# A change to a kernel

A Trainium2 kernel in Tile. Each change is traced through the code before it is run; then its result is given, and at the end why.

## The inputs

The reference program's inputs, by name, type and shape:

~~~text
L0_attn_x: float32 [1, 2048, 512]
L0_attn_w_qkv: float32 [1536, 512]
L0_attn_b_qkv: float32 [1536]
L0_attn_w_out: float32 [512, 512]
L0_attn_b_out: float32 [512]
L0_ffn_gate_W_packed: int32 [4096, 256]
L0_ffn_gate_scales: float32 [4096, 16]
L0_ffn_up_W_packed: int32 [4096, 256]
L0_ffn_up_scales: float32 [4096, 16]
L0_ffn_down_W_packed: int32 [512, 2048]
L0_ffn_down_scales: float32 [512, 128]
~~~

## The kernel

This version passes the check below.

~~~python
import math
from contextlib import ExitStack
import concourse.bass as bass
import concourse.tile as tile
from concourse import mybir
from concourse.masks import make_identity
from concourse._compat import with_exitstack
F32 = mybir.dt.float32
F16 = mybir.dt.float16
BF16 = mybir.dt.bfloat16
U32 = mybir.dt.uint32
I32 = mybir.dt.int32
AF = mybir.ActivationFunctionType
ALU = mybir.AluOpType
AX = mybir.AxisListType
P = 128
S = 2048
D = 512
H = 16
HD = 32
NT = S // P
NB = S // 512
NG = 8
NPAIR = H // 2
NQ = H // 4
EPS = 1e-5
STARTS = (0, 4, 12, 24)
MASKED = -1e30
@with_exitstack
def macaron_kernel(ctx: ExitStack, tc: tile.TileContext, x, packed, scales, wqk, bqk, wv, bv, wo, bo, out):
    nc = tc.nc
    PSUM = bass.MemoryType.PSUM
    const = ctx.enter_context(tc.tile_pool(name="const", bufs=1))
    res = ctx.enter_context(tc.tile_pool(name="res", bufs=1))
    small = ctx.enter_context(tc.tile_pool(name="small", bufs=2))
    store = ctx.enter_context(tc.tile_pool(name="store", bufs=1, space=bass.MemoryType.DRAM))
    ps_one = ctx.enter_context(tc.tile_pool(name="ps_one", bufs=7, space=PSUM))
    ps_acc = ctx.enter_context(tc.tile_pool(name="ps_acc", bufs=1, space=PSUM))
    xpair = [res.tile([P, 2, D], F32, tag=f"x{t}", name=f"x{t}") for t in range(NT // 2)]
    xs = [xpair[t // 2][:, t % 2, :] for t in range(NT)]
    def load_x(tb):
        for t in range(4 * tb, 4 * tb + 4):
            nc.sync.dma_start(out=xs[t], in_=x[t * P : (t + 1) * P, :])
    load_x(0)
    ident = const.tile([P, P], F32, tag="ident", name="ident")
    make_identity(nc, ident)
    eps = const.tile([P, 1], F32, tag="eps", name="eps")
    nc.gpsimd.memset(eps, EPS)
    ones_b = const.tile([P, P], BF16, tag="ones_b", name="ones_b")
    nc.gpsimd.memset(ones_b, 1.0)
    identb = const.tile([P, P], BF16, tag="identb", name="identb")
    make_identity(nc, identb)
    mask_f = const.tile([P, P], F32, tag="mask_f", name="mask_f")
    nc.gpsimd.memset(mask_f, 0.0)
    nc.gpsimd.affine_select(
        out=mask_f, in_=mask_f, compare_op=ALU.is_ge, fill=MASKED, base=0, pattern=[[-1, P]], channel_multiplier=1
    )
    mask_b = const.tile([P, P], BF16, tag="mask_b", name="mask_b")
    nc.gpsimd.tensor_copy(mask_b, mask_f)
    def norm_steps(phase, tb, t_out, temp, on_act=False):
        nm = f"{phase}_{tb}"
        mv = small.tile([P, 4, 2], F32, tag="mv", name=f"mv_{nm}")
        rstd = small.tile([P, 4], F32, tag="rstd", name=f"rstd_{nm}")
        nbias = small.tile([P, 4], F32, tag="nbias", name=f"nbias_{nm}")
        def moments(i):
            st = small.tile([P, 6], F32, tag="st", name=f"st_{nm}_{i}")
            nc.vector.bn_stats(out=st, in_=xs[4 * tb + i])
            nc.vector.bn_aggr(out=mv[:, i, :], in_=st)
        def stats(i):
            moments(i)
            moments(i + 1)
            if i == 2:
                nc.scalar.activation(rstd, mv[:, :, 1], AF.Sqrt, bias=eps)
                nc.vector.reciprocal(rstd, rstd)
                if on_act:
                    nc.vector.scalar_tensor_tensor(nbias, mv[:, :, 0], -1.0, rstd, ALU.mult, ALU.mult)
        xn = [None] * 4
        def normalize(i):
            xn[i] = temp(f"xn_{nm}_{i}")
            if on_act:
                nc.scalar.activation(xn[i], xs[4 * tb + i], AF.Identity, bias=nbias[:, i : i + 1], scale=rstd[:, i : i + 1])
            else:
                nc.vector.tensor_scalar(
                    xn[i], xs[4 * tb + i], mv[:, i, 0:1], rstd[:, i : i + 1], ALU.subtract, ALU.mult
                )
        def transpose(i):
            xnv = xn[i].rearrange("t (jc p b) -> t jc b p", jc=2, b=2)
            pt = ps_one.tile([P, 4, P], F32, tag="one", name=f"pt_{nm}_{i}")
            for k in range(4):
                nc.tensor.transpose(pt[:, k, :], xnv[:, k // 2, k % 2, :], ident)
            nc.scalar.copy(t_out[:, :, i * P : (i + 1) * P], pt)
        steps = [lambda i=i: stats(i) for i in (0, 2)]
        for i in range(5):
            if i < 4:
                steps.append(lambda i=i: normalize(i))
            if i > 0:
                steps.append(lambda i=i: transpose(i - 1))
        return steps
    def x_transposed(phase, tb):
        return res.tile([P, 4, 512], F32, tag=f"xT{tb}", name=f"xT_{phase}_{tb}")
    kept = {}
    def ffn(phase, finish, behind, ready=()):
        with tc.tile_pool(name=f"w{phase}", bufs=1) as wp, tc.tile_pool(name=f"dq{phase}", bufs=1) as dq, tc.tile_pool(
            name=f"act{phase}", bufs=1
        ) as ap:
            def load_codes(m, g, h):
                nm = f"{phase}_{m}_{g}_{h}"
                pk = dq.tile([P, 512], I32, tag="pk", name=f"pk_{nm}", bufs=2)
                sc = dq.tile([P, 512], F32, tag="sc", name=f"sc_{nm}", bufs=2)
                if m < 2:
                    cols = slice(256 * h, 256 * h + 256)
                    nc.sync.dma_start(out=pk.rearrange("p (c n) -> p c n", c=2), in_=packed[m][g][:, :, cols])
                    for c in range(2):
                        nc.sync.dma_start(
                            out=sc[:, bass.ts(c, 256)],
                            in_=scales[m][g, c][:, cols].unsqueeze(1).to_broadcast([8, 16, 256]),
                        )
                else:
                    nc.sync.dma_start(out=pk, in_=packed[m][g][:, h, :])
                    nc.sync.dma_start(out=sc, in_=scales[m][g, h].unsqueeze(1).to_broadcast([8, 16, 512]))
                return pk, sc
            def dequant_steps(m, g, h, pk, sc, dest):
                nm = f"{phase}_{m}_{g}_{h}"
                w = pk.bitcast(U32)
                mag = dq.tile([P, 512], U32, tag="mag", name=f"mag_{nm}")
                val = dq.tile([P, 512, 2], F16, tag="val", name=f"val_{nm}")
                f16 = mag.bitcast(F16)
                v16 = val.rearrange("p n b -> p (n b)")
                v32 = v16.bitcast(U32)
                tsc, stt = nc.vector.tensor_scalar, nc.vector.scalar_tensor_tensor
                def scaled(b):
                    o, v, s = dest(b), val[:, :, b], sc
                    if m < 2:
                        v, s = [t.rearrange("p (i n) -> p i n", i=4) for t in (v, s)]
                    else:
                        v, s = [t.rearrange("p (h n) -> p h n", h=2) for t in (v, s)]
                    stt(o, v, 0.25, s, ALU.mult, ALU.mult)
                return [
                    lambda: tsc(mag, w, 9, 0x0E00, ALU.logical_shift_left, ALU.bitwise_and),
                    lambda: stt(mag, w, 21, mag, ALU.logical_shift_left, ALU.bitwise_or),
                    lambda: tsc(mag, mag, 0x0E000E00, 0x40004000, ALU.bitwise_and, ALU.bitwise_or),
                    lambda: tsc(v32, w, 12, 0x8000, ALU.logical_shift_left, ALU.bitwise_and),
                    lambda: stt(w, w, 24, v32, ALU.logical_shift_left, ALU.bitwise_or),
                    lambda: tsc(v16, f16, 2.0, -4.0, ALU.mult, ALU.add),
                    lambda: nc.vector.tensor_tensor(v16, f16, v16, ALU.min),
                    lambda: stt(v32, w, 0x80008000, v32, ALU.bitwise_and, ALU.bitwise_or),
                    lambda: scaled(0),
                    lambda: scaled(1),
                ]
            def keep(key, w):
                kept[key] = store.tile(list(w.shape), F32, tag=f"kept_{key}", name=f"kept_{key}")
                nc.sync.dma_start(out=kept[key], in_=w)
            class Rows:
                def __init__(self, g, h):
                    self.w = wp.tile([P, 2, 7, 2, P], F32, tag="w", name=f"w_{phase}_{g}_{h}", bufs=2)
                    self.g, self.h = g, h
                    self.codes = [None, None]
                    if phase == 2:
                        nc.sync.dma_start(out=self.w, in_=kept[g, h])
                def load(self, m):
                    self.codes[m] = load_codes(m, self.g, self.h)
                def steps(self, m):
                    w = self.w[:, m]
                    a11, a21, a12, a22, s3, s2, s4 = [w[:, i] for i in range(7)]
                    eng = nc.gpsimd
                    return dequant_steps(
                        m, self.g, self.h, *self.codes[m],
                        lambda b: w[:, :4, b, :],
                    ) + [
                        lambda: eng.tensor_tensor(s3, a11, a21, ALU.subtract),
                        lambda: eng.tensor_tensor(a21, a21, a22, ALU.add),
                        lambda: eng.tensor_tensor(s2, a21, a11, ALU.subtract),
                        lambda: eng.tensor_tensor(s4, a12, s2, ALU.subtract),
                    ]
                def keep(self):
                    keep((self.g, self.h), self.w)
                def factors(self, m):
                    a11, s1, a12, a22, s3, s2, s4 = [self.w[:, m, i] for i in range(7)]
                    return [None, a11, a12, s4, a22, s1, s2, s3]
            xT, xsum = {}, {}
            def token_sums(tp, eng):
                b1, b2 = xT[2 * tp], xT[2 * tp + 1]
                t = xsum[tp] = wp.tile([P, 3, 2, 512], F32, tag=f"xsum{tp}", name=f"xsum_{phase}_{tp}")
                b11, b21, b12, b22 = b1[:, 0:2, :], b1[:, 2:4, :], b2[:, 0:2, :], b2[:, 2:4, :]
                t3, t2, t4 = [t[:, i] for i in range(3)]
                return [
                    lambda: eng.tensor_tensor(t3, b22, b12, ALU.subtract),
                    lambda: eng.tensor_tensor(b12, b12, b11, ALU.subtract),
                    lambda: eng.tensor_tensor(t2, b22, b12, ALU.subtract),
                    lambda: eng.tensor_tensor(t4, b21, t2, ALU.subtract),
                ]
            def token_factors(tp):
                b1, b2, t = xT[2 * tp], xT[2 * tp + 1], xsum[tp]
                b11, b21, t1, b22 = b1[:, 0:2, :], b1[:, 2:4, :], b2[:, 0:2, :], b2[:, 2:4, :]
                t3, t2, t4 = [t[:, i] for i in range(3)]
                return [None, b11, b21, b22, t4, t1, t2, t3]
            background = []
            def pump(n):
                for _ in range(min(n, len(background))):
                    background.pop(0)()
            def product(ps, a, b):
                for j in range(2):
                    nc.tensor.matmul(ps, lhsT=a[:, j, :], rhs=b[:, j, :], start=(j == 0), stop=(j == 1))
            stt, tt = nc.vector.scalar_tensor_tensor, nc.vector.tensor_tensor
            ORDER = (1, 2, 6, 7, 5, 4, 3)
            def slot(g, rows, tp, sums, fill, rate):
                b = token_factors(tp)
                inter = [
                    ap.tile(
                        [P, 2, 512], F32, tag=f"i{rows.h}_{tb}" if rows.h == 0 else f"i1_{tb % 2}",
                        name=f"inter_{phase}_{g}_{rows.h}_{tb}",
                    )
                    for tb in (2 * tp, 2 * tp + 1)
                ]
                gate = {}
                def gelu(cell, c):
                    nc.scalar.activation(c, c, AF.Gelu_apprx_tanh)
                    gate[cell] = c
                def gated(cell, c):
                    tt(inter[cell % 10 - 1][:, cell // 10 - 1, :], gate[cell], c, ALU.mult)
                for m, done in ((0, gelu), (1, gated)):
                    a = rows.factors(m)
                    nm = f"{phase}_{g}_{rows.h}_{tp}"
                    names = ("pg", "pu")
                    def temp(k, bufs=2):
                        return ap.tile([P, 512], F32, tag=k, name=f"{k}_{m}_{nm}", bufs=bufs)
                    for i in ORDER:
                        ps = ps_one.tile([P, 512], F32, tag="one", name=f"{names[m]}{i}_{nm}")
                        product(ps, a[i], b[i])
                        if i == 1:
                            u2 = temp("u2", 1)
                            nc.scalar.copy(u2, ps)
                        elif i == 2:
                            c11 = temp("c11")
                            tt(c11, ps, u2, ALU.add)
                            done(11, c11)
                        elif i == 6:
                            tt(u2, ps, u2, ALU.add)
                        elif i == 7:
                            u3 = temp("u3")
                            tt(u3, ps, u2, ALU.add)
                        elif i == 5:
                            u4 = temp("u4")
                            nc.scalar.copy(u4, ps)
                            c22 = temp("c22")
                            tt(c22, ps, u3, ALU.add)
                            nc.gpsimd.tensor_tensor(u4, u4, u2, ALU.add)
                            done(22, c22)
                        elif i == 4:
                            tt(u3, ps, u3, ALU.add)
                            done(21, u3)
                        else:
                            tt(u4, ps, u4, ALU.add)
                            done(12, u4)
                        pump(rate)
                        if sums:
                            sums.pop(0)()
                        if fill:
                            fill.pop(0)()
                return inter
            def down_pieces(g, tp, wd, inter):
                (i0a, i0b), (i1a, i1b) = inter
                s = ap.tile([P, 3, 2, 512], F32, tag="s", name=f"s_{phase}_{g}_{tp}")
                s3, s2, s4 = [s[:, i] for i in range(3)]
                eng, parts = (nc.gpsimd, 2) if phase == 1 else (nc.vector, 1)
                sums = []
                for q in range(parts):
                    cols = bass.ts(q, 512 // parts)
                    a11, a21, a12, a22, d3, d2, d4 = [t[:, :, cols] for t in (i0a, i0b, i1a, i1b, s3, s2, s4)]
                    sums += [
                        lambda o=d3, x=a11, y=a21: eng.tensor_tensor(o, x, y, ALU.subtract),
                        lambda o=a21, x=a21, y=a22: eng.tensor_tensor(o, x, y, ALU.add),
                        lambda o=d2, x=a21, y=a11: eng.tensor_tensor(o, x, y, ALU.subtract),
                        lambda o=d4, x=a12, y=d2: eng.tensor_tensor(o, x, y, ALU.subtract),
                    ]
                a = [None, i0a, i1a, s4, i1b, i0b, s2, s3]
                b11, t1, b21, b22, t3, t2, t4 = [wd[:, i] for i in range(7)]
                b = [None, b11, b21, b22, t4, t1, t2, t3]
                u = {}
                def piece(i, q):
                    nm = f"{phase}_{g}_{tp}_{q}"
                    ps = ps_one.tile([P, 2, 256], F32, tag="one", name=f"po{i}_{nm}")
                    for j in range(2):
                        for k in range(2):
                            nc.tensor.matmul(
                                ps[:, j, :], lhsT=a[i][:, k, bass.ts(2 * q + j, P)], rhs=b[i][:, k, :],
                                start=(k == 0), stop=(k == 1),
                            )
                    x1, x2 = xpair[4 * tp + q], xpair[4 * tp + 2 + q]
                    x11, x12, x21, x22 = [x_[:, :, h : h + 256] for x_ in (x1, x2) for h in (0, 256)]
                    def from_bank(dst, other):
                        stt(dst, ps, 0.5, other, ALU.mult, ALU.add)
                    def add(dst, other):
                        nc.gpsimd.tensor_tensor(dst, dst, other, ALU.add)
                    def copied(key, bufs):
                        u[key, q] = ap.tile([P, 2, 256], F32, tag=f"d{key}", name=f"d{key}_{nm}", bufs=bufs)
                        nc.scalar.mul(u[key, q], ps, 0.5)
                    if i == 1:
                        copied(2, 2)
                    elif i == 2:
                        from_bank(x11, x11)
                        add(x11, u[2, q])
                    elif i == 4:
                        from_bank(x21, x21)
                    elif i == 6:
                        from_bank(u[2, q], u[2, q])
                    elif i == 5:
                        copied(4, 1)
                        from_bank(x22, x22)
                        add(u[4, q], u[2, q])
                    elif i == 7:
                        from_bank(u[2, q], u[2, q])
                        add(x21, u[2, q])
                        add(x22, u[2, q])
                    else:
                        from_bank(u[4, q], u[4, q])
                        add(x12, u[4, q])
                        if g == NG - 1:
                            for t0 in (8 * tp + 2 * q, 8 * tp + 4 + 2 * q):
                                for t in (t0, t0 + 1):
                                    finish(t)
                order = [(i, q) for q in range(2) for i in (1, 2, 4)] + [(i, q) for q in range(2) for i in (6, 5, 7, 3)]
                return sums, [lambda i=i, q=q: piece(i, q) for i, q in order]
            def down_steps(wd, g):
                steps = []
                for c in range(2):
                    steps += dequant_steps(2, g, c, *load_codes(2, g, c), lambda b, c=c: wd[:, 2 * c : 2 * c + 2, b, :])
                b11, b12, b21, b22, t3, t2, t4 = [wd[:, i] for i in range(7)]
                eng = nc.gpsimd
                return steps + [
                    lambda: eng.tensor_tensor(t3, b22, b12, ALU.subtract),
                    lambda: eng.tensor_tensor(b12, b12, b11, ALU.subtract),
                    lambda: eng.tensor_tensor(t2, b22, b12, ALU.subtract),
                    lambda: eng.tensor_tensor(t4, b21, t2, ALU.subtract),
                ]
            def run(steps):
                for f in steps:
                    f()
            def normed(nm):
                return ap.tile([P, D], F32, tag="u3", name=nm, bufs=2)
            rows = Rows(0, 0)
            if phase == 1:
                rows.load(0)
                load_x(1)
                rows.load(1)
                load_x(2)
                load_x(3)
            for tb in range(NB):
                xT[tb] = ready[tb] if tb < len(ready) else x_transposed(f"f{phase}", tb)
            norms = [norm_steps(f"f{phase}", tb, xT[tb], normed) if tb >= len(ready) else [] for tb in range(NB)]
            run(norms[0])
            if phase == 1:
                run(rows.steps(0))
            run(norms[1] + token_sums(0, nc.vector))
            if phase == 1:
                run(rows.steps(1))
            background += norms[2] + norms[3] + token_sums(1, nc.gpsimd)
            fill = ([], [])
            for g in range(NG):
                second = Rows(g, 1)
                if phase == 1:
                    for m in range(2):
                        second.load(m)
                    for m in range(2):
                        background += second.steps(m)
                    rows.keep()
                first = [slot(g, rows, 0, *fill, 2 if g > 0 else 4)]
                pump(1 << 30)
                wd = wp.tile([P, 7, 2, 256], F32, tag="wd", name=f"wd_{phase}_{g}")
                if phase == 1:
                    background += down_steps(wd, g)
                    second.keep()
                else:
                    nc.sync.dma_start(out=wd, in_=kept[g])
                first.append(slot(g, rows, 1, [], [], 1))
                last = [slot(g, second, 0, [], [], 1)]
                pump(1 << 30)
                fill = down_pieces(g, 0, wd, [first[0], last[0]])
                if g + 1 < NG:
                    rows = Rows(g + 1, 0)
                    if phase == 1:
                        for m in range(2):
                            rows.load(m)
                            background += rows.steps(m)
                if phase == 1:
                    keep(g, wd)
                last.append(slot(g, second, 1, *fill, 2))
                pump(1 << 30)
                fill = down_pieces(g, 1, wd, [first[1], last[1]])
            run(fill[0])
            steps = behind(normed)
            for i, piece in enumerate(fill[1]):
                piece()
                if i > 1:
                    run(steps[:2])
                    del steps[:2]
            run(steps)
    def attention(xT, xT_f):
        with tc.tile_pool(name="aw", bufs=1) as aw, tc.tile_pool(name="qk", bufs=1) as qkp, tc.tile_pool(
            name="pp", bufs=3
        ) as pp, tc.tile_pool(name="an", bufs=2) as an:
            wqk_sb = aw.tile([P, 2, 4, P], F32, tag="wqk", name="wqk_0")
            nc.sync.dma_start(out=wqk_sb, in_=wqk[0])
            wv_sb = aw.tile([P, 4, D], F32, tag="wv", name="wv_sb")
            bv_sb = aw.tile([P, D], F32, tag="bv", name="bv_sb")
            bqk_sb = aw.tile([P, 2, NQ], F32, tag="bqk", name="bqk_sb")
            bo_sb = aw.tile([P, D], F32, tag="bo", name="bo_sb")
            wo_sb = aw.tile([P, 4, D], F32, tag="wo", name="wo_sb")
            nc.sync.dma_start(out=bqk_sb, in_=bqk)
            nc.sync.dma_start(out=wv_sb, in_=wv)
            nc.sync.dma_start(out=bv_sb, in_=bv.partition_broadcast(P))
            nc.sync.dma_start(out=wo_sb, in_=wo)
            nc.sync.dma_start(out=bo_sb, in_=bo.partition_broadcast(P))
            qT = [qkp.tile([P, S], F32, tag=f"qT{i}", name=f"qT{i}") for i in range(2)]
            kT = [qkp.tile([P, S], F32, tag=f"kT{i}", name=f"kT{i}") for i in range(2)]
            mrow = qkp.tile([P, S], BF16, tag="mrow", name="mrow")
            split = [qkp.tile([P, 4, 64], BF16, tag=f"split{i}", name=f"split{i}") for i in range(2)]
            for t in split:
                nc.gpsimd.memset(t, 0.0)
            dens = [qkp.tile([P, 512], F32, tag=f"den{i}", name=f"den{i}") for i in range(2)]
            for t in dens:
                nc.gpsimd.memset(t, 1.0)
            vaug = qkp.tile([P, NT, NPAIR // 2, 3 * HD], F32, tag="vaug", name="vaug")
            for t in range(NT):
                nc.gpsimd.memset(vaug[:, t, :, HD : 2 * HD], 1.0)
            def normed(nm):
                return an.tile([P, D], F32, tag="both", name=nm)
            norms = []
            for tb in (2, 3):
                xT.append(x_transposed("a", tb))
                norms += norm_steps("a", tb, xT[tb], normed, True)
            def project_qk(u):
                w = wqk_sb
                if u > 0:
                    w = aw.tile([P, 2, 4, P], F32, tag="wqk", name=f"wqk_{u}")
                    nc.sync.dma_start(out=w, in_=wqk[u])
                def piece(tb, j):
                    ps = ps_one.tile([P, 512], F32, tag="one", name=f"pqk_{u}_{j}_{tb}")
                    for k in range(4):
                        nc.tensor.matmul(ps, lhsT=w[:, j, k, :], rhs=xT[tb][:, k, :], start=(k == 0), stop=(k == 3))
                    bias = bqk_sb[:, j, u : u + 1]
                    if j == 0 or u == 0:
                        nc.scalar.activation((qT, kT)[j][u % 2][:, bass.ts(tb, 512)], ps, AF.Identity, bias=bias)
                    else:
                        nc.vector.tensor_scalar(kT[u % 2][:, bass.ts(tb, 512)], ps, bias, None, ALU.add)
                return [lambda tb=tb, j=j: piece(tb, j) for tb in range(NB) for j in range(2)]
            def project_v(half):
                def piece(t2):
                    ps = ps_one.tile([P, 2, 256], F32, tag="one", name=f"pv_{half}_{t2}")
                    for i in range(2):
                        t = 2 * t2 + i
                        for k in range(4):
                            nc.tensor.matmul(
                                ps[:, i, :],
                                lhsT=xT[t // 4][:, k, (t % 4) * P : (t % 4 + 1) * P],
                                rhs=wv_sb[:, k, bass.ts(half, 256)],
                                start=(k == 0),
                                stop=(k == 3),
                            )
                    for i in range(2):
                        nc.vector.tensor_tensor(
                            vaug[:, 2 * t2 + i, :, :].rearrange("p h (b d) -> p h b d", d=HD)[:, :, ::2, :],
                            ps[:, i, :].rearrange("p (h b d) -> p h b d", b=2, d=HD),
                            bv_sb[:, bass.ts(half, 256)].rearrange("p (h b d) -> p h b d", b=2, d=HD),
                            ALU.add,
                        )
                return [lambda t2=t2: piece(t2) for t2 in range(NT // 2)]
            def project_out(u):
                def piece(t):
                    po = ps_one.tile([P, 512], F32, tag="one", name=f"pp_{u}_{t}")
                    nc.tensor.matmul(
                        po, lhsT=attnT[u][:, bass.ts(t, P)], rhs=wo_sb[:, u, :], start=True, stop=True
                    )
                    nc.vector.tensor_tensor(xs[t], po, xs[t], ALU.add)
                return [lambda t=t: piece(t) for t in range(NT)]
            def quadrant(p, a):
                r = 2 * (p % 2) + a
                return slice(HD * r, HD * r + HD)
            later, divisions = [], []
            pending, avs = [], [None]
            def run_later(now):
                while later and later[0][0] <= now:
                    later.pop(0)[1]()
            def maxima(p):
                q, k = qT[(p // 2) % 2], kT[(p // 2) % 2]
                for g in range(NB):
                    parts = an.tile([P, 2, 4, g + 1], F32, tag=f"parts{g}", name=f"parts_{p}_{g}")
                    steps = [(i, kb) for i in range(4) for kb in range(g)] + [(i, g) for i in (3, 2, 1, 0)]
                    for i, kb in steps:
                        n = 512 if kb < g else (i + 1) * P
                        ps = [None, None]
                        on_pe = p == 0 and kb == g
                        def matmuls(a):
                            r = quadrant(p, a)
                            ps[a] = ps_one.tile([P, 512], F32, tag="one", name=f"pm_{p}_{g}_{i}_{kb}_{a}")
                            nc.tensor.matmul(
                                ps[a][:, :n], lhsT=q[r, bass.ts(4 * g + i, P)], rhs=k[r, kb * 512 : kb * 512 + n],
                                start=True, stop=not on_pe,
                            )
                        def mask():
                            if on_pe:
                                for a in range(2):
                                    nc.tensor.matmul(ps[a][:, n - P : n], lhsT=identb, rhs=mask_b, start=False, stop=True)
                        def rest(now):
                            for a in range(2):
                                if kb == g and not on_pe:
                                    own = ps[a][:, n - P : n]
                                    nc.vector.tensor_tensor(own, own, mask_f, ALU.add)
                                nc.vector.tensor_reduce(parts[:, a, i, kb : kb + 1], ps[a][:, :n], AX.X, ALU.max)
                            if i == 0 and kb == g:
                                finish(now)
                        def finish(now):
                            nmax = an.tile([P, 2, 4], F32, tag="nmax", name=f"nmax_{p}_{g}")
                            nc.vector.tensor_reduce(nmax, parts, AX.X, ALU.max, negate=True)
                            sp = split[g % 2]
                            left = nmax
                            for j in range(3):
                                piece = sp.rearrange("p i (a c) -> p a i c", c=HD)[:, :, :, j]
                                nc.gpsimd.tensor_copy(piece, left)
                                if j < 2:
                                    nxt = an.tile([P, 2, 4], F32, tag=f"left{j}", name=f"left{j}_{p}_{g}")
                                    nc.gpsimd.tensor_tensor(nxt, left, piece, ALU.subtract)
                                    left = nxt
                            def rows(g=g, sp=sp):
                                h = slice(64 * (p % 2), 64 * (p % 2) + 64)
                                row = ps_one.tile([P, 512], BF16, tag="one", name=f"row_{p}_{g}")
                                for b in range(4):
                                    nc.tensor.transpose(row[h, bass.ts(b, P)], sp[:, b, :], identb)
                                nc.scalar.copy(mrow[h, bass.ts(g, 512)], row[h, :])
                            later.append((now + 3, rows))
                        yield matmuls, mask, rest, kb == g
            attnT = {}
            def attend(p):
                q, k, m = qT[(p // 2) % 2], kT[(p // 2) % 2], mrow
                if p % 2 == 0:
                    attnT[p // 2] = an.tile([P, S], F32, tag="attnT", name=f"attnT_{p // 2}", bufs=3)
                dst = attnT[p // 2]
                def values(g, c, off, pt):
                    if c == 0:
                        avs[0] = ps_acc.tile([P, 512], F32, tag="acc", name=f"av_{p}_{g}")
                    av = avs[0]
                    for a in range(2):
                        nc.tensor.matmul(
                            av[64 * a : 64 * a + 64, off:],
                            lhsT=vaug[:, c, p % 4, HD * a : HD * a + 2 * HD],
                            rhs=pt[:, a, off:],
                            start=(c == 0),
                            stop=(c == 4 * g + 3),
                        )
                    if c == 4 * g + 3:
                        both = an.tile([P, 512], F32, tag="both", name=f"both_{p}_{g}")
                        nc.scalar.copy(both, av)
                        rc = dens[g % 2]
                        for a in range(2):
                            v0, d0 = (0, HD) if a == 0 else (3 * HD, 2 * HD)
                            nc.sync.dma_start(out=rc[v0 : v0 + HD, :], in_=both[d0 : d0 + HD, :])
                        def chunk(j):
                            nc.vector.reciprocal(rc[:, bass.ts(j, P)], rc[:, bass.ts(j, P)])
                            for a in range(2):
                                v = slice(3 * HD * a, 3 * HD * a + HD)
                                nc.gpsimd.tensor_tensor(
                                    dst[quadrant(p, a), bass.ts(4 * g + j, P)],
                                    both[v, bass.ts(j, P)], rc[v, bass.ts(j, P)], ALU.mult,
                                )
                        divisions.extend([lambda: None] * 2 + [lambda j=j: chunk(j) for j in range(4)])
                for g in range(NB):
                    for c in range(4 * g + 4):
                        off = max(0, c - 4 * g) * P
                        ps = [None, None]
                        def maxrows(a):
                            r = quadrant(p, a)
                            ps[a] = ps_one.tile([P, 512], F32, tag="one", name=f"ps_{p}_{g}_{c}_{a}")
                            nc.tensor.matmul(
                                ps[a][:, off:],
                                lhsT=ones_b[r.start : r.start + 3, :],
                                rhs=m[r.start : r.start + 3, g * 512 + off : (g + 1) * 512],
                                start=True, stop=False,
                            )
                        def matmuls(a):
                            r = quadrant(p, a)
                            nc.tensor.matmul(
                                ps[a][:, off:],
                                lhsT=k[r, bass.ts(c, P)],
                                rhs=q[r, g * 512 + off : (g + 1) * 512],
                                start=False, stop=True,
                            )
                        def rest():
                            pt = pp.tile([P, 2, 512], F32, tag="pt", name=f"pt_{p}_{g}_{c}")
                            scale = 1.0 / math.sqrt(HD)
                            plain = off
                            if c >= 4 * g:
                                plain = off + P
                                own = pt[:, :, off:plain]
                                for a in range(2):
                                    nc.scalar.copy(own[:, a], ps[a][:, off:plain])
                                nc.gpsimd.affine_select(
                                    out=own, in_=own, compare_op=ALU.is_ge, fill=MASKED, base=0,
                                    pattern=[[0, 2], [1, P]], channel_multiplier=-1,
                                )
                            if plain < 512:
                                for a in range(2):
                                    nc.scalar.activation(pt[:, a, plain:], ps[a][:, plain:], AF.Exp, scale=scale)
                            if plain > off:
                                nc.scalar.activation(own, own, AF.Exp, scale=scale)
                            pending.append(lambda args=(g, c, off, pt): values(*args))
                            if len(pending) > 2:
                                pending.pop(0)()
                        yield maxrows, matmuls, rest, c >= 4 * g
            now = 0
            def spread(*lists):
                out = [[] for _ in range(NB)]
                for pieces in lists:
                    n = len(pieces) // NB
                    for g in range(NB):
                        out[g] += pieces[n * g : n * g + n]
                return out
            def block_of(n):
                return max(g for g in range(NB) if STARTS[g] <= n)
            def after_step(diagonal, fill):
                nonlocal now
                now += 1
                run_later(now)
                if divisions:
                    divisions.pop(0)()
                if diagonal:
                    for _ in range(-(-len(fill[0]) // fill[1])):
                        fill[0].pop(0)()
                    fill[1] -= 1
            qk, v = project_qk(0), project_v(0)
            for piece in qk[:4]:
                piece()
                for step in norms[:3]:
                    step()
                del norms[:3]
            fill = qk[4:6] + v[:2] + qk[6:8] + v[2:]
            for n, (matmuls, mask, rest, diagonal) in enumerate(maxima(0)):
                for a in range(2):
                    matmuls(a)
                mask()
                rest(now)
                now += 1
                run_later(now)
                for step in norms[:2]:
                    step()
                del norms[:2]
                if n >= 4 and (n - STARTS[block_of(n)]) % (block_of(n) + 1) == 0:
                    fill.pop(0)()
            assert not fill
            plan = {
                0: lambda: spread(project_qk(1)),
                2: lambda: spread(project_qk(2)),
                3: lambda: spread(project_out(0)),
                4: lambda: spread(project_v(1)[2:] + [lambda: None] * 2, project_qk(3)),
                5: lambda: spread(project_out(1)),
            }
            for p in range(NPAIR):
                fills = plan[p]() if p in plan else [[] for _ in range(NB)]
                if p == 4:
                    for piece in project_v(1)[:2]:
                        piece()
                extra = {}
                if p + 1 == NPAIR:
                    o2, o3 = project_out(2), project_out(3)
                    fills = [o2[:4], o2[4:8], o2[8:12] + o3[:4], o2[12:] + o3[8:12]]
                    for i in range(4):
                        extra.setdefault(STARTS[3] + 1 + 2 * i, []).append(o3[4 + i])
                    for tb in range(2):
                        xT_f.append(x_transposed("f2", tb))
                        steps = norm_steps(
                            "f2", tb, xT_f[tb], lambda nm: an.tile([P, D], F32, tag="xn", name=nm)
                        )
                        for i, step in enumerate(steps):
                            extra.setdefault(STARTS[3] + (2 + i if tb == 0 else 9 + i // 2), []).append(step)
                ahead = maxima(p + 1) if p + 1 < NPAIR else iter(())
                for n, (maxrows, matmuls, rest, diagonal) in enumerate(attend(p)):
                    if n in STARTS:
                        fill = [fills[STARTS.index(n)], 4]
                    if p == 0 and n < NT:
                        nc.gpsimd.tensor_tensor(xs[n], xs[n], bo_sb, ALU.add)
                    other = next(ahead, None)
                    for a in range(2):
                        maxrows(a)
                        if other:
                            other[0](a)
                    for a in range(2):
                        matmuls(a)
                    if other:
                        other[1]()
                        other[2](now)
                    rest()
                    after_step(diagonal, fill)
                    for step in extra.get(n, ()):
                        step()
            assert not later
            while pending:
                pending.pop(0)()
            while divisions:
                divisions.pop(0)()
            for piece in o3[12:]:
                piece()
    xT_a = []
    def norms_behind(temp):
        steps = []
        for tb in range(2):
            xT_a.append(x_transposed("a", tb))
            steps += norm_steps("a", tb, xT_a[tb], temp)
        return steps
    ffn(1, lambda t: None, norms_behind)
    xT_f = []
    attention(xT_a, xT_f)
    ffn(2, lambda t: nc.sync.dma_start(out=out[t * P : (t + 1) * P, :], in_=xs[t]), lambda temp: [], xT_f)
def kernel(
    L0_attn_x,
    L0_attn_w_qkv,
    L0_attn_b_qkv,
    L0_attn_w_out,
    L0_attn_b_out,
    L0_ffn_gate_W_packed,
    L0_ffn_gate_scales,
    L0_ffn_up_W_packed,
    L0_ffn_up_scales,
    L0_ffn_down_W_packed,
    L0_ffn_down_scales,
):
    import numpy as np
    import concourse.bacc as bacc
    from concourse.bass_utils import run_bass_kernel_spmd
    def rows(w):
        return np.asarray(w).reshape(NG, 2, P, 2, -1)
    def codes(w):
        return rows(w).reshape(NG, 2, P, 2, 2, P).transpose(0, 5, 4, 1, 3, 2).reshape(NG, P, 2, 512)
    def blocks(s):
        return rows(s).reshape(NG, 2, P, 2, 2, 8).transpose(0, 4, 5, 1, 3, 2).reshape(NG, 2, 8, 512)
    wqkv, bqkv = np.asarray(L0_attn_w_qkv), np.asarray(L0_attn_b_qkv)
    layout = {
        "x": np.asarray(L0_attn_x).reshape(S, D),
        "gate_codes": codes(L0_ffn_gate_W_packed),
        "gate_scales": blocks(L0_ffn_gate_scales),
        "up_codes": codes(L0_ffn_up_W_packed),
        "up_scales": blocks(L0_ffn_up_scales),
        "down_codes": np.asarray(L0_ffn_down_W_packed).T.reshape(NG, 2, P, D).transpose(0, 2, 1, 3),
        "down_scales": np.asarray(L0_ffn_down_scales).T.reshape(NG, 2, 8, D),
        "wqk": wqkv[: 2 * D].reshape(2, NQ, P, 2, P, 2).transpose(1, 4, 0, 3, 5, 2).reshape(NQ, P, 2, 4, P),
        "bqk": bqkv[: 2 * D].reshape(2, NQ, P).transpose(2, 0, 1),
        "wv": wqkv[2 * D :].reshape(D, 2, P, 2).transpose(2, 1, 3, 0).reshape(P, 4, D),
        "bv": bqkv[2 * D :],
        "wo": np.asarray(L0_attn_w_out).T.reshape(4, P, D).transpose(1, 0, 2),
        "bo": np.asarray(L0_attn_b_out),
    }
    nc = bacc.Bacc("TRN2", target_bir_lowering=False, num_devices=1)
    arrays, t = {}, {}
    for name, a in layout.items():
        a = np.ascontiguousarray(a)
        arrays[f"in_{name}"] = a
        t[name] = nc.dram_tensor(f"in_{name}", a.shape, mybir.dt.from_np(a.dtype), kind="ExternalInput").ap()
    out = nc.dram_tensor("out_0", (S, D), F32, kind="ExternalOutput").ap()
    names = ("gate", "up", "down")
    with tile.TileContext(nc) as tc:
        with tc.manual_schedule():
            macaron_kernel(
                tc, t["x"], [t[f"{n}_codes"] for n in names], [t[f"{n}_scales"] for n in names],
                t["wqk"], t["bqk"], t["wv"], t["bv"], t["wo"], t["bo"], out,
            )
    r = run_bass_kernel_spmd(nc, [arrays], core_ids=[0])
    return r.results[0]["out_0"].reshape(1, S, D)
~~~

## The check

Each version is built for the chip and then run in the instruction-level simulator with its race detector on. The run must end, and the outputs must be finite and agree with the reference within bounds. A version can fail by a data race, a semaphore race, a deadlock, NaN or inf, wrong values, a read of memory that it has not written, or a refusal by the build. The simulator fills memory that was never written with NaN and refuses most reads of bytes that still belong to an earlier tile. Tile gives a tile its slot at its first write; tiles of one tag take their slots in the order in which the code first writes them, while other ready work may be reordered; a deadlock over slots is found when the kernel is built.

## Change 1, to the kernel above

~~~diff
--- before.py
+++ after.py
@@ -562,7 +562,7 @@
                                     dst[quadrant(p, a), bass.ts(4 * g + j, P)],
                                     both[v, bass.ts(j, P)], rc[v, bass.ts(j, P)], ALU.mult,
                                 )
-                        divisions.extend([lambda: None] * 2 + [lambda j=j: chunk(j) for j in range(4)])
+                        divisions.extend([None] * 2 + [lambda j=j: chunk(j) for j in range(4)])
                 for g in range(NB):
                     for c in range(4 * g + 4):
                         off = max(0, c - 4 * g) * P
@@ -616,12 +616,14 @@
                 return out
             def block_of(n):
                 return max(g for g in range(NB) if STARTS[g] <= n)
-            def after_step(diagonal, fill):
+            def after_step(diagonal, fill, masks):
                 nonlocal now
                 now += 1
                 run_later(now)
-                if divisions:
-                    divisions.pop(0)()
+                if divisions and not (divisions[0] and diagonal and masks):
+                    step = divisions.pop(0)
+                    if step:
+                        step()
                 if diagonal:
                     for _ in range(-(-len(fill[0]) // fill[1])):
                         fill[0].pop(0)()
@@ -688,14 +690,15 @@
                         other[1]()
                         other[2](now)
                     rest()
-                    after_step(diagonal, fill)
+                    after_step(diagonal, fill, other is not None)
                     for step in extra.get(n, ()):
                         step()
             assert not later
             while pending:
                 pending.pop(0)()
-            while divisions:
-                divisions.pop(0)()
+            for step in divisions:
+                if step:
+                    step()
             for piece in o3[12:]:
                 piece()
     xT_a = []
~~~

### Trace

1. The diff, hunk by hunk.
 - Hunk 1: the two spacer entries queued by `divisions.extend` become `None` instead of no-op lambdas. The chunk lambdas are unchanged.
 - Hunk 2: `after_step` gains `masks`. It pops an entry unless the head is a chunk, the step is diagonal and `masks` is true.
 - Hunk 3: the call passes `other is not None`. The final drain becomes a `for` over `divisions` that skips `None`.
 - Touched in effect: emission times of `chunk(j)`, and so the lifetimes of `both` (pool `an`, 2 slots), `dens[0]`, `dens[1]` and `attnT` (3 slots). No shape, bank or tag changes.

2. Python soundness. Can `None` be called anywhere? `divisions` is consumed in two places. One is `after_step`, guarded by `if step:`. The other is the final loop, guarded the same way. The first `maxima(0)` loop calls `run_later(now)` directly and never `after_step`, so there is one caller and it passes three arguments. `step` inside `after_step` is a plain local, and no queued lambda refers to a free `step`. Closed by the guards.

3. When is `masks` true? `ahead = maxima(p + 1)` for p < 7. It yields, per g, 4g offdiagonal and 4 diagonal items: 4 + 8 + 12 + 16 = 40. `attend(p)` also yields 4 + 8 + 12 + 16 = 40. So `other` is set at every n of p = 0..6, and never at p = 7. Diagonal steps are n = 0–3, 8–11, 20–23 and 36–39, from `c >= 4 * g` and STARTS.

4. When are chunks queued? `rest` appends to `pending` and pops one when more than two are held, so values of step n are emitted in `rest` of step n + 2. The last c of g = 0, 1, 2 is at n = 3, 11, 23, so the extends fall at n = 5, 13, 25. For g = 3 (n = 39) the extend falls at n = 1 of the next p, since `pending` is not emptied between values of p. Each extend precedes that step's `after_step`.

5. First trip, p = 0, queue empty until n = 5.
 - n = 5 and 6 pop `None`; n = 7 runs chunk 0 of g0. n = 8–11 hold. n = 12 runs chunk 1.
 - n = 13: g1 extends, leaving [c2, c3 of g0, None, None, c0..c3 of g1]. n = 13 and 14 run c2, c3; n = 15 and 16 pop `None`; n = 17–19 run c0..c2 of g1; n = 20–23 hold; n = 24 runs c3.
 - n = 25: g2 extends an empty queue. n = 25 and 26 pop `None`; n = 27–30 run its four chunks. The queue is empty well before n = 36.

6. Middle trip, p = 1..6.
 - n = 1: g3 of p − 1 extends. Its head is `None`, so the condition `divisions[0] and diagonal and masks` is falsy and the pop proceeds on a diagonal step; n = 2 likewise. n = 3 holds; n = 4 runs c0.
 - n = 5: g0 extends. n = 5–7 run c1..c3 of the old g3. n = 8 and 9 pop `None`; n = 10 and 11 hold; n = 12 runs c0 of g0.
 - n = 13: g1 extends. n = 13–15 run c1..c3 of g0; n = 16 and 17 pop `None`; n = 18 and 19 run c0, c1 of g1; n = 20–23 hold; n = 24 runs c2.
 - n = 25: g2 extends with c3 of g1 still queued. n = 25 runs that c3; n = 26 and 27 pop `None`; n = 28–31 run g2's chunks. The queue is empty at n = 32, so each p starts alike.

7. Does a reused `dens[g % 2]` get overwritten before its last chunk? The DMA `out=rc[v0 : v0 + HD, :]` overwrites all 512 columns, so a chunk emitted after the next DMA of the same parity would compute with the wrong denominator.
 - dens[0]: g0's chunks end at n = 15, g2 writes at n = 25. g2's end at n = 31, g0 of the next p writes at n = 5.
 - dens[1]: old g3's chunks end at n = 7, g1 writes at n = 13. g1's end at n = 25, g3 writes at n = 1 of the next p.
 The tightest margin is g3 to g1, six steps. The overlap at n = 25 involves g1 in dens[1] and g2 writing dens[0], which are different tiles.

8. Can three `both` tiles be live in two slots? That would mean a slot wait on a chunk emitted later.
 - n = 5: both_0 is first written while both_3 of p − 1 is live; its slot is that of both_2 of p − 1, last read at n = 31.
 - n = 13: both_1 takes the slot of the old both_3, last read at n = 7, while both_0 is live.
 - n = 25: both_2 takes both_0's slot, last read at n = 15, while both_1 awaits c3.
 - n = 1 of the next p: both_3 takes both_1's slot, finished at n = 25.
 At most two are live, and every reader of an evicted tile is already emitted. No slot cycle arises.

9. The last trip, p = 7: `masks` is False, so every step pops. n = 1 extends g3 of p = 6: n = 1 and 2 pop `None`, n = 3–6 run its chunks. g0 queued at n = 5 runs at n = 9–12, g1 at n = 15–18, g2 at n = 27–30. The queue is empty entering p = 7 in both versions, so the old timing holds here.

10. Do the `attnT` readers still follow the writers? `project_out(0)` runs during p = 3, and its last chunk (p = 1, g3) is at p = 2, n = 7. `project_out(1)` in p = 5 needs chunks that end at p = 4, n = 7. `project_out(2)` in p = 7 needs chunks ending at p = 6, n = 7. For `o3`: pieces 0–3 are at n ≥ 20, after n = 12; pieces 4–7 at n = 25–31, after n = 18; pieces 8–11 at n ≥ 36, after n = 30; pieces 12–15 follow the final drain. attnT_3 is first written at p = 6, n = 12, long after attnT_0's last read in p = 3.

11. Final drain. `pending` is flushed first, which queues six entries for p = 7, g3. The `for` runs all four chunks; no chunk extends the list during iteration, and nothing uses `divisions` afterwards. `o3[12:]` then reads complete columns.

12. Neighbours on the engines. A moved chunk emits a VectorE reciprocal and two GpSimd multiplies with unchanged operands in SBUF. Both inputs, `both[v]` and `rc[v]`, share partitions 0–31 or 96–127. A chunk waits only for DMAs and reciprocals emitted earlier; nothing emitted before it waits for it. The ordering across engines is Tile's dependency tracking, which follows the emission order traced above. Moving the chunks later adds no backward edge.

13. Weighing. The one real hazard is a backlog carrying chunks beyond the reuse of `dens` or `both`. The counts show the backlog peaking at n = 25 with one old chunk, and it is cleared in that same step. The riskiest access is c3 of g1 reading `rc` after g2's DMAs are emitted, closed by `rc = dens[g % 2]` and the two slots of `both`. The forecast is that this version will pass.

Verdict before the run: it passes the check (chance of passing: 96 in 100).

### Result

The version passed the check. It also gave the right result on a Trainium2 chip.

## Why change 1 passed

A near version deadlocked:

~~~text
DeadlockException: Deadlock detected!
Tile both_1_1_7728 (needed by I-7729, InstTensorCopy from kernel.py::552) is waiting for a slot of tag 'both' of pool 'an' (bufs=2); all of that tag's slots are held by both_0_3_7429, both_1_0_7532.
Tile av_1_2_7756 (needed by I-7757, InstMatmult from kernel.py::543) is waiting for a slot of tag 'acc' of pool 'ps_acc' (bufs=1); all of that tag's slots are held by av_1_1_7557.
If the tiles on a line above must be live at the same time, raise bufs= for their tag or give some of them another tag.
  line 758, in kernel: with tile.TileContext(nc) as tc:
~~~

From that version to this one:

~~~diff
--- before.py
+++ after.py
@@ -563,5 +563,5 @@
                                     both[v, bass.ts(j, P)], rc[v, bass.ts(j, P)], ALU.mult,
                                 )
-                        divisions.extend([lambda: None] * 2 + [lambda j=j: chunk(j) for j in range(4)])
+                        divisions.extend([None] * 2 + [lambda j=j: chunk(j) for j in range(4)])
                 for g in range(NB):
                     for c in range(4 * g + 4):
@@ -621,6 +621,8 @@
                 now += 1
                 run_later(now)
-                if divisions and not (diagonal and masks):
-                    divisions.pop(0)()
+                if divisions and not (divisions[0] and diagonal and masks):
+                    step = divisions.pop(0)
+                    if step:
+                        step()
                 if diagonal:
                     for _ in range(-(-len(fill[0]) // fill[1])):
@@ -695,6 +697,7 @@
             while pending:
                 pending.pop(0)()
-            while divisions:
-                divisions.pop(0)()
+            for step in divisions:
+                if step:
+                    step()
             for piece in o3[12:]:
                 piece()
~~~

The most fragile place is the first write of `both` at n = 13 of p = 1..6, in `nc.scalar.copy(both, av)`. Pool `an` gives the tag two slots, so every chunk reading the previous pair's g3 tile must be emitted by then.

Here the test holds a diagonal step only if `divisions[0]` is truthy. The two `None` entries queued at n = 1 are popped at n = 1 and 2. Chunk 0 runs at n = 4 and chunks 1–3 at n = 5–7, so the slot is free six steps before n = 13.

The near version held no-op lambdas too. At p = 1 nothing pops at n = 1–3, the spacers go at n = 4 and 5, chunks 0 and 1 at n = 6 and 7, n = 8–11 hold, and chunk 2 runs at n = 12. Chunk 3 would be popped in `after_step` of n = 13, after `rest` has already emitted the write of `both_1_1`. It cannot go ahead of that write either: its reciprocal reads `rc`, which is `dens[1]` for both tiles and which the DMAs from `both_1_1` rewrite first, so each waits for the other.

The message names that state: `both_1_1_7728` waits while `both_0_3_7429` and `both_1_0_7532` hold both slots. The `acc` line follows, since `av_1_1_7557` awaits the copy.

The rule, from the code and the message: the last reader of an evicted tile must be emitted before the tile that needs its slot, if that reader cannot go ahead of that tile's write. In the kernel before the change every step popped, so the old g3's chunks ended at n = 6, seven steps before n = 13.

The trace in hindsight. The forecast was right. Steps 6 and 8 decided it: the old g3's chunks end at n = 7 and `both_1` is written at n = 13.

Step 13 is false where it says "the backlog peaking at n = 25 with one old chunk". By the trace's own step 6, three old chunks remain when g0 extends at n = 5 and again when g1 extends at n = 13, nine entries each time, against seven at n = 25. The overlap at n = 13 lasts until n = 15, so it is not cleared in one step. Step 12 is inexact where it says "A chunk waits only for DMAs and reciprocals emitted earlier": its multiplies also read `both`, which `nc.scalar.copy(both, av)` writes.

The pass settles the doubts about slots of `both` and reuse of `dens`.

To carry over. When a change holds back queued work on some steps, spacers included, count for every buffer that work reads whether its last reader is emitted before the write that needs the slot, starting where a backlog crosses a loop boundary.
